# A change to a kernel

A Trainium2 kernel in Tile. Each change is traced through the code before it is run; then its result is given, and at the end why.

## The inputs

The reference program's inputs, by name, type and shape:

~~~text
x: float32 [384, 1024]
src: int32 [12672]
dst: int32 [12672]
edge_type_5: int32 [12672]
edge_type_6: int32 [12672]
L0_gnn_edge_type_weights: float32 [4]
L0_gnn_wq: float32 [1024, 1024]
L0_gnn_bq: float32 [1024]
L0_gnn_wk: float32 [1024, 1024]
L0_gnn_bk: float32 [1024]
L0_gnn_wv: float32 [1024, 1024]
L0_gnn_bv: float32 [1024]
L0_gnn_wiq: float32 [1024, 1024]
L0_gnn_biq: float32 [1024]
L0_gnn_wik: float32 [1024, 1024]
L0_gnn_bik: float32 [1024]
L0_gnn_wiv: float32 [1024, 1024]
L0_gnn_biv: float32 [1024]
L0_gnn_wo: float32 [1024, 1024]
L0_gnn_bo: float32 [1024]
L1_gnn_w_in: float32 [1024, 768]
L1_gnn_b_in: float32 [768]
L1_gnn_basis: float32 [2, 4, 768, 768]
L1_gnn_comp: float32 [2, 6, 4]
L1_gnn_root: float32 [2, 768, 768]
L1_gnn_conv_bias: float32 [2, 768]
L1_gnn_bn_gamma: float32 [2, 768]
L1_gnn_bn_beta: float32 [2, 768]
L1_gnn_w_out: float32 [768, 1024]
L1_gnn_b_out: float32 [1024]
L1_gnn_ln_gamma: float32 [1024]
L1_gnn_ln_beta: float32 [1024]
~~~

## The kernel

This version passes the check below. Parts that the changes do not touch are left out, as marked.

~~~python
import math
from contextlib import ExitStack
import numpy as np
import concourse.bass as bass
import concourse.tile as tile
from concourse import mybir
from concourse._compat import with_exitstack
F32 = mybir.dt.float32
F16 = mybir.dt.float16
BF16 = mybir.dt.bfloat16
I32 = mybir.dt.int32
AF = mybir.ActivationFunctionType
ALU = mybir.AluOpType
P = 128
N = 384
NT = N // P
E = 12672
EC = E // P
D = 1024
KD = D // P
H = 16
HD = D // H
DC = 768
KC = DC // P
HC = DC // 2
HN = N // 2
R = 6
B = 4
L = 2
LN_EPS = 1e-5
BN_EPS = 1e-5
NEG = -1e30
MT = 4
PER = 27
PAD = MT * PER
PIECES = (0, 3, 6, 9, 12, 15, 18, 21, 24, PER)
MCELLS, ACELLS = N * N, N * R * N
BQ, BK, BV, BIQ, BIK, BIV, B_IN, CB, GAM, BET, NCOL = 0, 8, 16, 24, 32, 40, 48, 54, 66, 78, 90
R_BO, R_BOUT, R_LNG, R_LNB = range(4)
@with_exitstack
def gnn_kernel(ctx: ExitStack, tc: tile.TileContext, out, x, edges, chunks, cols, rows, small,
               wq, wk, wv, wiq, wik, wiv, wo, w_in, basis, root, w_out):
    nc = tc.nc
    PSUM = bass.MemoryType.PSUM
    ctx.enter_context(tc.manual_schedule(engines={mybir.EngineType.PE, mybir.EngineType.Pool, mybir.EngineType.SP,
                                                  mybir.EngineType.DVE}))
    const = ctx.enter_context(tc.tile_pool(name="const", bufs=1))
    wpool = ctx.enter_context(tc.tile_pool(name="wpool", bufs=5))
    keep = ctx.enter_context(tc.tile_pool(name="keep", bufs=1))
    tiny = ctx.enter_context(tc.tile_pool(name="tiny", bufs=4))
    tables = ctx.enter_context(tc.tile_pool(name="tables", bufs=1, space=bass.MemoryType.DRAM))
    psum = ctx.enter_context(tc.tile_pool(name="psum", bufs=1, space=PSUM))
    ring = list(range(8))
    def bank(i, name):
        return psum.tile([P, 512], F32, tag=f"bank{i}", name=name)
    def next_bank(name, among=range(8)):
        i = next(i for i in ring if i in among)
        ring.remove(i)
        ring.append(i)
        return bank(i, name)
    def wload(src, name):
        w = wpool.tile([P, *src.shape[1:]], F32, tag="w", name=name)
        nc.sync.dma_start(w, src)
        return w
    turn = [0]
    def evacuate(dst, src, bias=None, relu=False):
        turn[0] ^= 1
        if turn[0]:
            if relu:
                nc.scalar.activation(dst, src, AF.Relu, bias=0.0 if bias is None else bias)
            elif bias is not None:
                nc.scalar.activation(dst, src, AF.Identity, bias=bias)
            else:
                nc.scalar.copy(dst, src)
        elif relu:
            if bias is None:
                nc.vector.tensor_scalar(dst, src, 0.0, None, ALU.max)
            else:
                nc.vector.tensor_scalar(dst, src, bias, 0.0, ALU.add, ALU.max)
        elif bias is not None:
            nc.vector.tensor_scalar(dst, src, bias, None, ALU.add)
        else:
            nc.vector.tensor_copy(dst, src)
    x_sb = keep.tile([P, NT, D], F32, name="x_sb")
    for t in range(NT):
        nc.sync.dma_start(x_sb[:, t, :], x[t * P:(t + 1) * P, :])
    cols_sb = const.tile([P, NCOL], F32, name="cols_sb")
    nc.scalar.dma_start(cols_sb, cols)
    small_sb = const.tile([P, 52], F32, name="small_sb")
    jp = const.tile([P, P], I32, name="jp")
    nc.gpsimd.iota(jp, pattern=[[1, P]], base=0, channel_multiplier=-1)
    ident = const.tile([P, P], F32, name="ident")
    nc.vector.tensor_scalar(ident, jp, 0.0, None, ALU.is_equal)
    ones = const.tile([P, P], F32, name="ones")
    nc.gpsimd.memset(ones, 1.0)
    hT = keep.tile([P, KD, N], F32, tag="hT", name="hT")
    mask8 = keep.tile([P, NT, N], F32, tag="mask8", name="mask8")
    def row_sums(src, n=2):
        st = tiny.tile([P, 4, 6], F32, tag="st", name="st")[:, :n, :]
        for j in range(n):
            nc.vector.bn_stats(st[:, j, :], src(j))
        return st
    def row_spread(st):
        mv = tiny.tile([P, 2], F32, tag="mv", name="mv")
        nc.vector.bn_aggr(mv, st.rearrange("p a b -> p (a b)"))
        sd = tiny.tile([P, 1], F32, tag="sd", name="sd")
        nc.vector.tensor_scalar(sd, mv[:, 1:2], LN_EPS, None, ALU.add)
        nc.scalar.activation(sd, sd, AF.Sqrt)
        return mv, sd
    def spread_of_x(t):
        return row_spread(row_sums(lambda j: x_sb[:, t, j * 512:(j + 1) * 512]))
    def norm(t, h, mv, sd, parts=1):
        nc.vector.reciprocal(sd, sd)
        for cs in np.split(np.arange(D), parts):
            cs = slice(cs[0], cs[-1] + 1)
            nc.vector.tensor_scalar(h[:, cs], x_sb[:, t, cs], mv[:, 0:1], sd, ALU.subtract, ALU.mult)
    def relu_T(dst, t, h, turns=(None, None)):
        for k in range(0, KD, 4):
            ps = next_bank("ps_h")
            for j in range(4):
                nc.tensor.transpose(ps[:, j * P:(j + 1) * P], h[:, (k + j) * P:(k + j + 1) * P], ident)
            if turns[k // 4] is not None:
                turn[0] = turns[k // 4]
            evacuate(dst[:, k:k + 4, t * P:(t + 1) * P], ps.rearrange("p (k n) -> p k n", k=4), relu=True)
    mtab = [tables.tile([MCELLS + P, 1], F32, name=f"mtab{i}") for i in range(MT)]
    atab = [tables.tile([ACELLS + P, 1], F32, name=f"atab{i}") for i in range(2)]
    keys_d = tables.tile([PAD, P], I32, name="keys_d")
    def edge_steps(ep):
        nat = ep.tile([EC, 3, P], I32, name="nat")
        nc.sync.dma_start(nat, chunks)
        edges_i = ep.tile([P, 4, EC], I32, name="edges_i")
        nc.sync.dma_start(edges_i, edges)
        none = ep.tile([P, NT * N], F32, tag="V1", name="none")
        nc.gpsimd.memset(none, 8.0 * NEG)
        zero = ep.tile([P, NT * N], F32, tag="V2", name="zero")
        nc.gpsimd.memset(zero, 0.0)
        yield
        cell_n = ep.tile([EC, P], F32, name="cell_n")
        nc.vector.scalar_tensor_tensor(cell_n, nat[:, 0, :], float(N), nat[:, 1, :], ALU.mult, ALU.add)
        keys_n = ep.tile([EC, P], I32, name="keys_n")
        nc.vector.scalar_tensor_tensor(keys_n, cell_n, 8.0, nat[:, 2, :], ALU.mult, ALU.add)
        nc.gpsimd.dma_start(keys_d[:EC], keys_n)
        own = ep.tile([P, 2, PAD], F32, name="own")
        sr = ep.tile([P, EC], F32, name="sr")
        key = ep.tile([P, EC], F32, name="key")
        nc.vector.scalar_tensor_tensor(own[:, 0, :EC], edges_i[:, 0, :], float(N), edges_i[:, 1, :], ALU.mult, ALU.add)
        nc.vector.scalar_tensor_tensor(key, own[:, 0, :EC], 8.0, edges_i[:, 3, :], ALU.mult, ALU.add)
        nc.vector.scalar_tensor_tensor(sr, edges_i[:, 0, :], float(R), edges_i[:, 3, :], ALU.mult, ALU.add)
        nc.vector.scalar_tensor_tensor(own[:, 1, :EC], sr, float(N), edges_i[:, 1, :], ALU.mult, ALU.add)
        part = ep.tile([P, 1], F32, name="part")
        nc.vector.tensor_scalar(part, jp[:, 0:1], -1.0, None, ALU.mult)
        away = ep.tile([P, 2, PAD], F32, name="away")
        for i, n in ((0, MCELLS), (1, ACELLS)):
            nc.vector.tensor_scalar(away[:, i, :EC], own[:, i, :EC], part, -1.0, ALU.subtract, ALU.mult)
            nc.vector.tensor_scalar(away[:, i, :EC], away[:, i, :EC], float(n), None, ALU.add)
        later = ep.tile([P, P], F32, name="later")
        nc.vector.tensor_scalar(later, jp, 0.0, None, ALU.is_gt)
        weigh = ep.tile([P, P], F32, name="weigh")
        nc.vector.tensor_scalar(weigh, later, 1023.0, 1.0, ALU.mult, ALU.add)
        nc.sync.dma_start(small_sb, small.to_broadcast([P, 52]))
        for i in range(MT):
            nc.sync.dma_start(mtab[i][:MCELLS, :].rearrange("(p f) o -> p (f o)", p=P), none)
        sp = ep.tile([P, 3, 4], F32, name="sp")
        nc.vector.scalar_tensor_tensor(sp[:, 0, :], small_sb[:, 0:4], -1.0, small_sb[:, 0:4], ALU.mult, ALU.min)
        nc.scalar.activation(sp[:, 0, :], sp[:, 0, :], AF.Exp)
        nc.vector.tensor_scalar(sp[:, 0, :], sp[:, 0, :], 1.0, None, ALU.add)
        nc.scalar.activation(sp[:, 0, :], sp[:, 0, :], AF.Ln)
        nc.vector.scalar_tensor_tensor(sp[:, 1, :], small_sb[:, 0:4], 0.0, sp[:, 0, :], ALU.max, ALU.add)
        nc.vector.tensor_scalar(sp[:, 2, :], sp[:, 1, :], 8.0, None, ALU.mult)
        code = ep.tile([P, EC], I32, name="code")
        nc.vector.tensor_scalar(code, edges_i[:, 2, :], 3.0, None, ALU.add)
        nc.vector.tensor_scalar(code, code, 3, None, ALU.bitwise_and)
        pick = ep.tile([P, EC], F32, name="pick")
        m_val = const.tile([P, EC], F32, name="m_val")
        nc.vector.tensor_scalar(m_val, code, 0.0, sp[:, 2, 0:1], ALU.is_equal, ALU.mult)
        for k in range(1, 4):
            nc.vector.tensor_scalar(pick, code, float(k), sp[:, 2, k:k + 1], ALU.is_equal, ALU.mult)
            nc.vector.tensor_tensor(m_val, m_val, pick, ALU.add)
        count = const.tile([P, 2, PAD], F32, name="count")
        at = const.tile([P, 2, PAD], I32, name="at")
        def tables_in(r):
            return MT if r < EC - (MT - 1) * PER else MT - 1
        def find_cells(p):
            r0, r1 = PIECES[p:p + 2]
            nt = tables_in(r0)
            keys, cells = [ep.tile([P, MT * 3, P], I32, tag=tag, name=tag, bufs=bufs)[:, :nt * (r1 - r0)]
                           for tag, bufs in (("keys", 3), ("cells", 1))]
            nc.sync.dma_start(keys.rearrange("p (j c) n -> p j (c n)", j=nt),
                              keys_d.rearrange("(j c) n -> j (c n)", j=MT)[None, :nt, r0 * P:r1 * P]
                              .to_broadcast([P, nt, (r1 - r0) * P]))
            nc.vector.tensor_scalar(cells, keys, 3, None, ALU.logical_shift_right)
            def rounds(v):
                return v.rearrange("p (j c) -> p j c", j=MT)[:, :nt, r0:r1]
            def find(i, row, mine, times, least):
                for n in range(nt * (r1 - r0)):
                    c = n // (r1 - r0) * PER + r0 + n % (r1 - r0)
                    same = ep.tile([P, P], F32, tag="same", name="same", bufs=2)
                    nc.vector.scalar_tensor_tensor(same, row[:, n, :], mine[:, c:c + 1], times,
                                                   ALU.is_equal, ALU.mult, accum_out=count[:, i, c:c + 1])
                off = ep.tile([P, MT, 3], F32, tag="off", name="off", bufs=2)[:, :nt, :]
                nc.vector.scalar_tensor_tensor(off, rounds(count[:, i, :]), least, rounds(away[:, i, :]),
                                               ALU.is_ge, ALU.mult)
                nc.vector.tensor_tensor(rounds(at[:, i, :]), off, rounds(own[:, i, :]), ALU.add)
            find(0, cells, own[:, 0, :], later, 1.0)
            return lambda: find(1, keys, key, weigh, 1024.0)
        def put_mask(c):
            nc.gpsimd.indirect_dma_start(mtab[c // PER][:, :], bass.IndirectOffsetOnAxis(at[:, 0, c:c + 1], 0),
                                         m_val[:, c:c + 1], None)
        def put_count():
            i, c = next(counts)
            nc.gpsimd.indirect_dma_start(atab[0 if i < 9 else i % 2][:, :],
                                         bass.IndirectOffsetOnAxis(at[:, 1, c:c + 1], 0),
                                         count[:, 1, c:c + 1], None, compute_op=ALU.add)
        def clear(i, r):
            nc.sync.dma_start(atab[i][:ACELLS, :].rearrange("(r p f) o -> r p (f o)", p=P, r=R)[r], zero)
        counts = enumerate(j * PER + r for r in range(PER) for j in range(tables_in(r)))
        def put_rounds(p):
            for r in range(*PIECES[p:p + 2]):
                for j in range(tables_in(r)):
                    put_mask(j * PER + r)
                for _ in range(r // 14):
                    put_count()
        rest = [find_cells(p) for p in range(3)]
        put_rounds(0)
        put_rounds(1)
        for find_more in rest:
            find_more()
        for step in range(2, 18):
            yield
            for i in {5: (0,), 6: (1,), 7: (2, 3), 8: (4, 5)}.get(step, (step - 4,) if 10 <= step < 16 else ()):
                clear(i // R, i % R)
            if step in (6, 8, 10, 12, 14, 16):
                find_cells(step // 2)()
            for p in {3: (2,), 9: (3,), 10: (4,), 11: (5,), 16: (6, 7), 17: (8,)}.get(step, ()):
                put_rounds(p)
        yield
        for i in range(EC - 13):
            put_count()
            if i == 1:
                V = [mask8] + [ep.tile([P, NT, N], F32, tag=f"V{j}", name=f"V{j}") for j in range(1, MT)]
                for v, tab in zip(V, mtab):
                    nc.gpsimd.dma_start(v, tab[:MCELLS, :].rearrange("(t p d) o -> p t (d o)", p=P, t=NT))
                for v in V[1:]:
                    given = ep.tile([P, NT, N], F32, tag="given", name="given")
                    nc.vector.tensor_scalar(given, v, 4.0 * NEG, None, ALU.is_gt)
                    nc.vector.copy_predicated(mask8, given.bitcast(I32), v)
                for n in range(NT):
                    blk = mask8[:, n, n * P:(n + 1) * P]
                    bare = ep.tile([P, P], F32, tag="bare", name="bare", bufs=2)
                    nc.vector.scalar_tensor_tensor(bare, blk, 4.0 * NEG, ident, ALU.is_lt, ALU.mult)
                    nc.vector.copy_predicated(blk, bare.bitcast(I32), sp[:, 2, 3:4].to_broadcast([P, P]))
    A = None
    def mix(l, r, At, bs=range(B)):
        for b in bs:
            w = small_sb[:, 4 + (l * R + r) * B + b:][:, :1]
            if r == 0:
                nc.scalar.activation(At[:, b], A[:, r], AF.Identity, scale=w)
            else:
                nc.vector.scalar_tensor_tensor(At[:, b], A[:, r], w, At[:, b], ALU.mult, ALU.add)
    sums = {}
    def add_up(r):
        sums[r] = late.tile([P, N], F32, tag="sum", name="sum", bufs=2)
        nc.gpsimd.tensor_tensor(sums[r], A[:, r, 0, :], A[:, r, 1, :], ALU.add)
        nc.gpsimd.tensor_tensor(sums[r], sums[r], A[:, r, 2, :], ALU.add)
    def add_tables(tab, *rs):
        for r in rs:
            nc.gpsimd.dma_start(A[:, r], tab[r], accum_op=ALU.add)
    def share(r):
        ps = next_bank("ps_cnt", ring[1:])
        nc.tensor.matmul(ps[:, :N], ones, sums[r], start=True, stop=True)
        rn = late.tile([P, N], F32, tag="rn", name="rn", bufs=2)
        nc.vector.tensor_scalar(rn, ps[:, :N], 1.0, None, ALU.max)
        nc.vector.reciprocal(rn, rn)
        nc.gpsimd.tensor_tensor(A[:, r], A[:, r], rn[:, None, :].to_broadcast([P, NT, N]), ALU.mult)
        if r + 2 < R:
            add_up(r + 2)
    with ExitStack() as inner:
        ap = inner.enter_context(tc.tile_pool(name="attn", bufs=2))
        def act_tile(name):
            return ap.tile([P, KD, N], F32, tag="T", name=name, bufs=4)
        def quarter(X, i, j):
            return X[:, i * 4:i * 4 + 4, j * HN:(j + 1) * HN]
        def node_sum(T, i, X, dst):
            a, b = {1: (quarter(X, 0, 1), quarter(X, 0, 0)), 2: (quarter(X, 1, 1), T.get(1)),
                    3: (quarter(X, 1, 1), quarter(X, 0, 1)), 4: (quarter(X, 1, 0), T.get(2))}[i]
            nc.vector.tensor_tensor(dst, a, b, ALU.subtract)
            T[i] = dst
        def output_sums(a, S):
            for i, x, y, op in ((0, a[1][0], a[1][1], ALU.add), (1, S[:, 0], a[0][0], ALU.subtract),
                                (2, a[0][0], a[1][0], ALU.subtract), (3, a[0][1], S[:, 1], ALU.subtract)):
                nc.vector.tensor_tensor(S[:, i], x, y, op)
            return S
        def multiply(ps, a, b, start=False):
            for k in range(4):
                nc.tensor.matmul(ps, a[:, k, :], b[:, k, :], start=start and k == 0, stop=(k == 3),
                                 skip_group_check=not start)
        def open_banks(name):
            pb, pc, pa = [next_bank(name)[:, :HN] for _ in range(3)]
            return pa, pb, pc
        def project(w, src, bias, name, on_part=None):
            dst = act_tile(name)
            for part in range(4):
                wt_ = wload(w[part], f"w_{name}")
                ps = [next_bank(f"ps_{name}") for _ in range(2)]
                cuts = (slice(0, HN), slice(HN, N)) if src is hT and part == 0 else (slice(0, N),)
                for c in cuts:
                    for o in range(2):
                        for k in range(KD):
                            nc.tensor.matmul(ps[o][:, c], wt_[:, k, o * P:(o + 1) * P], src[:, k, c],
                                             start=(k == 0 and c.start == 0), stop=(k == KD - 1 and c.stop == N),
                                             skip_group_check=True)
                for o in range(2):
                    oc = part * 2 + o
                    nc.scalar.activation(dst[:, oc, :], ps[o][:, :N], AF.Identity,
                                         bias=cols_sb[:, bias + oc:bias + oc + 1])
                if on_part:
                    on_part(part)
                fill(1)
            return dst
        def fill(n):
            for _ in range(n):
                if next(steps, "end") == "end":
                    break
        boB = ap.tile([P, D], F32, name="boB", bufs=1)
        with tc.tile_pool(name="edge", bufs=1, side="right") as ep:
            xn = ap.tile([P, NT, D], F32, tag="T", name="xn", bufs=4)
            with tc.manual_schedule(engines={mybir.EngineType.Activation}):
                def norm_on_act(t, mv, sd):
                    nc.vector.reciprocal(sd, sd)
                    off = tiny.tile([P, 1], F32, tag="off1", name="off1")
                    nc.vector.scalar_tensor_tensor(off, mv[:, 0:1], -1.0, sd, ALU.mult, ALU.mult)
                    nc.scalar.activation(xn[:, t, :], x_sb[:, t, :], AF.Identity, bias=off, scale=sd)
                half = lambda t: lambda j: x_sb[:, t, j * 512:(j + 1) * 512]
                ms0 = row_spread(row_sums(half(0)))
                st1 = row_sums(half(1))
                norm_on_act(0, *ms0)
                ms1 = row_spread(st1)
                st2 = row_sums(half(2))
                norm_on_act(1, *ms1)
                ms2 = row_spread(st2)
                relu_T(hT, 0, xn[:, 0, :], (0, 0))
                norm(2, xn[:, 2, :], *ms2, parts=2)
                relu_T(hT, 1, xn[:, 1, :], (1, 0))
                relu_T(hT, 2, xn[:, 2, :], (1, 0))
            steps = edge_steps(ep)
            q = project(wq, hT, BQ, "q")
            T = {}
            def sum_tile(i):
                return ep.tile([P, 4, HN], F32, tag=f"T{i}", name="T")
            plan = [(*i, part) for i in (("k", wk, BK), ("k2", wik, BIK), ("v", wv, BV)) for part in range(4)]
            loaded, S = [], []
            def prepare():
                name, w, _, part = plan[len(loaded)]
                wt_ = wload(w[part], f"w_{name}")
                loaded.append([[wt_[:, i * 4:i * 4 + 4, o * P:(o + 1) * P] for i in range(2)] for o in range(2)])
                S.append(output_sums(loaded[-1], ep.tile([P, 4, 4, P], F32, tag="S", name="S", bufs=2)))
            def at_the_end(part):
                if part == 3:
                    for i in (1, 2, 3, 4):
                        node_sum(T, i, hT, sum_tile(i))
                    prepare()
            q2 = project(wiq, q, BIQ, "q2", at_the_end)
            ctx.enter_context(tc.manual_schedule(engines={mybir.EngineType.Activation}))
            made = {}
            rest = lambda: None
            for n, (name, w, bias, part) in enumerate(plan):
                src = made["k"] if name == "k2" else hT
                if part == 0:
                    dst = made[name] = act_tile(name)
                if n + 1 < len(plan):
                    prepare()
                if n == 2:
                    nc.sync.dma_start(boB, rows[R_BO:R_BO + 1, :].to_broadcast([P, D]))
                if n < 10:
                    fill(1)
                a, s = loaded[n], S[n]
                pa, pb, pc = open_banks(f"ps_{name}")
                quads = [[dst[:, 2 * part + o, j * HN:(j + 1) * HN] for j in range(2)] for o in range(2)]
                bs = [cols_sb[:, bias + 2 * part + o:][:, :1] for o in range(2)]
                multiply(pa, a[0][0], quarter(src, 0, 0), True)
                multiply(pc, s[:, 0], T[1], True)
                nc.scalar.activation(quads[0][0], pa, AF.Identity, bias=bs[0])
                nc.scalar.activation(quads[1][1], pc, AF.Identity, bias=bs[1])
                rest()
                multiply(pa, s[:, 1], T[2])
                nc.scalar.activation(quads[0][1], pa, AF.Identity, bias=bs[0])
                multiply(pb, a[0][1], quarter(src, 1, 0), True)
                nc.vector.tensor_tensor(quads[0][0], quads[0][0], pb, ALU.add)
                ends = part == 3 and name != "v"
                follow = dst if name == "k" else hT
                if ends:
                    node_sum(T, 1, follow, sum_tile(1))
                multiply(pa, s[:, 2], T[3])
                nc.vector.tensor_tensor(quads[1][1], quads[1][1], pa, ALU.add)
                multiply(pc, s[:, 3], quarter(src, 1, 1))
                nc.vector.tensor_tensor(quads[0][1], quads[0][1], pc, ALU.add)
                if ends:
                    node_sum(T, 2, follow, sum_tile(2))
                    node_sum(T, 3, follow, sum_tile(3))
                def rest(pa=pa, a=a, t=T[4], out=quads[1][0], b=bs[1], follow=follow if ends else None):
                    multiply(pa, a[1][1], t)
                    nc.scalar.activation(out, pa, AF.Identity, bias=b)
                    if follow is not None:
                        node_sum(T, 4, follow, sum_tile(4))
                if name == "v" and part < NT:
                    nc.vector.tensor_tensor(x_sb[:, part, :], x_sb[:, part, :], boB, ALU.add)
            rest()
            k2, v = made["k2"], made["v"]
            v2 = ap.tile([P, NT, D], F32, tag="T", name="v2", bufs=4)
            def second_v(half, t, w):
                ps = next_bank("ps_v2", (4, 5, 6, 7))
                for k in range(KD):
                    nc.tensor.matmul(ps, v[:, k, t * P:(t + 1) * P], w[k // 4][:, k % 4, :],
                                     start=(k == 0), stop=(k == KD - 1))
                return lambda: nc.scalar.copy(v2[:, t, half * 512:(half + 1) * 512], ps)
            for half in range(2):
                w = [wload(wiv[half, j], "w_v2") for j in range(2)]
                for t in range(NT - 2 * half):
                    second_v(half, t, w)()
            fill(1000)
        late = ctx.enter_context(tc.tile_pool(name="late", bufs=1, side="right"))
        soft_stack = ExitStack()
        soft = soft_stack.enter_context(tc.tile_pool(name="soft", bufs=1, side="right"))
        At = late.tile([P, B, NT, N], F32, name="At")
        A = late.tile([P, R, NT, N], F32, tag="A", name="A")
        prA = keep.tile([P, KD, N], F32, tag="hT", name="prA")
        prB = soft.tile([P, KD, N], F32, name="prB")
# ... lines 428 to 430 left out
        STEPS = (H // 2) * NT
        def pair(g):
            return g // NT, g % NT
        def probs(g):
            i = g % 8
            return (prA if i < 4 else prB)[:, 2 * (i % 4):2 * (i % 4) + 2, :]
        score = {}
        def scores(g):
            hc, t = pair(g)
            score[g] = [bank(g % 2 * 2 + j, "ps_s") for j in range(2)]
            for j in range(2):
                ho = slice(j * HD, (j + 1) * HD)
                nc.tensor.matmul(score[g][j][:, :N], q2[ho, hc, t * P:(t + 1) * P], k2[ho, hc, :],
                                 start=True, stop=True)
        total = {}
        def exponents(g):
            t = g % NT
            total[g] = tiny.tile([P, 2], F32, tag="total", name="total")
            tops = tiny.tile([P, 2], F32, tag="top", name="top")
            s = []
            for j, ps in enumerate(score.pop(g)):
                s.append(soft.tile([P, N], F32, tag="s", name="s", bufs=4))
                nc.vector.tensor_tensor_reduce(s[j], ps[:, :N], mask8[:, t, :], -scale, 3.0e38,
                                               ALU.add, ALU.min, tops[:, j:j + 1])
            for j in range(2):
                nc.scalar.activation(probs(g)[:, j, :], s[j], AF.Exp, bias=tops[:, j:j + 1], scale=-1.0,
                                     accum_out=total[g][:, j:j + 1])
        def normalise(g):
            inv = tiny.tile([P, 2], F32, tag="inv", name="inv")
            nc.vector.reciprocal(inv, total.pop(g))
            for j in range(2):
                nc.vector.tensor_scalar(probs(g)[:, j, :], probs(g)[:, j, :], inv[:, j:j + 1], None, ALU.mult)
        def turned(g):
            return At[:, g % 4, 0:2, :]
        def turn_probs(g):
            p, m = pair(g)
            for j in range(2):
                ps = next_bank("ps_pT", (4, 5, 6))
                for t in range(NT):
                    nc.tensor.transpose(ps[:, t * P:(t + 1) * P], probs(NT * p + t)[:, j, m * P:(m + 1) * P], ident)
                (nc.scalar.copy if j else nc.vector.tensor_copy)(turned(g)[:, j, :], ps[:, :N])
        pso = {}
        def gather(g):
            p, m = pair(g)
            if m == 0:
                pso[p] = bank(7, "ps_o")
            for j in range(2):
                h = 2 * p + j
                nc.tensor.matmul(pso[p][j * HD:(j + 1) * HD, :N], v2[:, m, h * HD:(h + 1) * HD], turned(g)[:, j, :],
                                 start=(m == 0), stop=(m == NT - 1))
            if m == NT - 1:
                nc.scalar.activation(attT[:, p, :], pso.pop(p)[:, :N], AF.Identity, bias=cols_sb[:, BIV + p:BIV + p + 1])
        def multiply_o(ps, t, half, ks):
            for k in ks:
                nc.tensor.matmul(ps, attT[:, k, t * P:(t + 1) * P], w_o[half][k // 4][:, k % 4, :],
                                 start=(k == 0), stop=(k == KD - 1))
        LEAD = 5
# ... lines 488 to 500 left out
        for g in range(STEPS + 1):
# ... lines 502 to 510 left out
            if g == STEPS:
                ps_y = [next_bank("ps_y", range(7)) for _ in range(2)]
                multiply_o(ps_y[0], 0, 0, range(KD - 1))
            if g > 0:
                gather(g - 1)
            if f + 2 == STEPS:
                w_x = [act_tile("w_x") for _ in range(2)]
                for half in range(2):
                    nc.sync.dma_start(w_x[half], w_in[half])
                tabs = [tab[:ACELLS, :].rearrange("(t p r d) o -> r p t (d o)", p=P, r=R, t=NT) for tab in atab]
                w_first = [wload(basis[0, 0, part], "w_c") for part in range(3)]
                w_first += [wload(basis[0, 1, part], "w_c") for part in range(2)]
                for r in range(R):
                    nc.sync.dma_start(A[:, r], tabs[0][r])
                add_tables(tabs[1], 0, 1, 2)
                add_up(0)
                add_up(1)
                add_tables(tabs[1], 3, 4, 5)
        soft_stack.close()
        xtp = ctx.enter_context(tc.tile_pool(name="xtp", bufs=2, side="right"))
        spare = xtp.tile([P, 3, 4, HN], F32, tag="XT", name="spare")
        XT = xtp.tile([P, KC, N], F32, tag="XT", name="XT")
        T4 = keep.tile([P, 4, HN], F32, tag="mask8", name="T4")
        T = {}
        S = At.rearrange("p b t n -> p (b t n)")
        S = [S[:, i * 2048:(i + 1) * 2048].rearrange("p (i k o) -> p i k o", i=4, k=4) for i in range(2)]
        a = [[[w_x[oc // 3][:, i * 4:i * 4 + 4, oc % 3 * P:(oc % 3 + 1) * P] for i in range(2)]
              for oc in (2 * p, 2 * p + 1)] for p in range(3)]
        h2T = keep.tile([P, KD, N], F32, tag="hT", name="h2T")
        xn = ap.tile([P, NT, D], F32, tag="T", name="xn", bufs=4)
        for t in range(NT):
            last = t == NT - 1
            for half in range(2):
                hs = slice(half * 512, (half + 1) * 512)
                if last and half:
                    for j in range(2):
                        ps = next_bank("ps_y")[:, :256]
                        cs = slice(j * 256, (j + 1) * 256)
                        for k in range(KD):
                            nc.tensor.matmul(ps, attT[:, k, t * P:(t + 1) * P], w_o[1][k // 4][:, k % 4, cs],
                                             start=(k == 0), stop=(k == KD - 1))
                        add_y(512 + j * 256, ps)
                    continue
                if t:
                    ps = next_bank("ps_y")
                    multiply_o(ps, t, half, range(KD))
                else:
                    ps = ps_y[half]
                    if half == 0:
                        multiply_o(ps_y[1], 0, 1, range(KD - 1))
                    multiply_o(ps, 0, half, [KD - 1])
                if half == 0:
                    st = tiny.tile([P, 4, 6], F32, tag="st", name="st")
                def add_y(c0, ps):
                    cs = slice(c0, c0 + ps.shape[1])
                    nc.vector.tensor_tensor(x_sb[:, t, cs], ps, x_sb[:, t, cs], ALU.add)
                    for c in range(c0, cs.stop, 256):
                        nc.vector.bn_stats(st[:, c // 256, :], x_sb[:, t, c:c + 256])
                add_y(half * 512, ps)
            norm(t, xn[:, t, :], *row_spread(st), parts=2 if last else 1)
            if not last:
                output_sums(a[t], S[t])
            if t:
                relu_T(h2T, t - 1, xn[:, t - 1, :])
        banks = [open_banks("ps_x") for _ in range(2)]
        def first_products(p):
            pa, pb, _ = banks[p]
            multiply(pa, a[p][0][0], quarter(h2T, 0, 0), True)
            multiply(pb, a[p][0][1], quarter(h2T, 1, 0), True)
        first_products(0)
        relu_T(h2T, NT - 1, xn[:, NT - 1, :], (0, 1))
        first_products(1)
        for i in (1, 2, 3):
            node_sum(T, i, h2T, spare[:, i - 1])
        node_sum(T, 4, h2T, T4)
        rest = lambda: None
        for p in range(3):
            s = S[p % 2]
# ... lines 589 to 594 left out
            def add_up_quad(quad, ps):
                nc.vector.tensor_tensor(quad, quad, ps, ALU.add)
                nc.scalar.activation(quad, quad, AF.Relu)
            nc.scalar.activation(quads[0][0], pa, AF.Identity, bias=bs[0])
            add_up_quad(quads[0][0], pb)
            multiply(pc, s[:, 0], T[1], True)
            nc.scalar.activation(quads[1][1], pc, AF.Identity, bias=bs[1])
            rest()
            multiply(pa, s[:, 1], T[2])
            nc.scalar.activation(quads[0][1], pa, AF.Identity, bias=bs[0])
# ... lines 605 to 608 left out
            if p == 0:
                output_sums(a[2], S[0])
            def rest(pa=pa, x=a[p][1][1], quad=quads[1][0], b=bs[1]):
                multiply(pa, x, T[4])
                nc.scalar.activation(quad, pa, AF.Relu, bias=b)
        rest()
    with tc.tile_pool(name="conv", bufs=1) as cp:
        def block(X, n, i):
            return X.rearrange("p (c i) n -> p i c n", i=2)[:, i, :, n * P:(n + 1) * P]
        def node_sums(X):
            S = cp.tile([P, 4, 3, P], F32, tag="S", name="S")
            for i, a, b, op in ((0, block(X, 1, 0), block(X, 1, 1), ALU.add), (1, S[:, 0], block(X, 0, 0), ALU.subtract),
                                (2, block(X, 0, 0), block(X, 1, 0), ALU.subtract),
                                (3, block(X, 0, 1), S[:, 1], ALU.subtract)):
                nc.vector.tensor_tensor(S[:, i], a, b, op)
            return S
        def weight_sums(w):
            T13 = keep.tile([P, 3, 2, HC], F32, tag="hT", name="T13")
            T2 = keep.tile([P, 3, HC], F32, tag="mask8", name="T2")
            for c in range(3):
                nc.vector.tensor_tensor(T13[:, c], w[c][:, :, HC:], w[c][:, 0, :].rearrange("p (o d) -> p o d", o=2),
                                        ALU.subtract)
                nc.vector.tensor_tensor(T2[:, c], w[c][:, 1, HC:], T13[:, c, 0], ALU.subtract)
            return T13[:, :, 0], T2, T13[:, :, 1]
        def last_sums(w, T2):
            T4 = cp.tile([P, 3, HC], F32, tag="T4", name="T4")
            for c in range(3):
                nc.vector.tensor_tensor(T4[:, c], w[c][:, 1, :HC], T2[:, c], ALU.subtract)
            return T4
        w_first = [w_first[:3], w_first[3:]]
        def load_basis(l, b):
            w = w_first.pop(0) if w_first else []
            return w + [wload(basis[l, b, part], "w_c") for part in range(len(w), 3)]
        def shares(*rs):
            return lambda: [share(r) for r in rs]
        def mixes(l, r, *bs):
            return lambda: mix(l, r, At, bs)
# ... lines 646 to 655 left out
        def go_between(*site):
            between.pop(site, lambda: None)()
        S = node_sums(XT)
        w = load_basis(0, 0)
        T = weight_sums(w)
        for l in range(L):
            H_ = []
            rest = lambda: None
            for b in range(B):
                H_.append(cp.tile([P, NT, DC], F32, tag="H", name="H", bufs=4))
# ... lines 666 to 668 left out
                def times(ps, x, y, start=False):
                    for c in range(3):
                        nc.tensor.matmul(ps, x[:, c], y(c), start=start and c == 0, stop=(c == 2),
                                         skip_group_check=not start)
# ... lines 673 to 692 left out
                nc.vector.tensor_tensor(hs[1][1], hs[1][1], pa, ALU.add)
                def rest(pa=pa, X=XT, T4=T4, dst=hs[1][0]):
                    times(pa, block(X, 1, 1), lambda c: T4[:, c])
                    nc.scalar.copy(dst, pa)
                if b + 1 < B:
                    w = load_basis(l, b + 1)
                    T = weight_sums(w)
                go_between(l, b, 4)
            w = [wload(root[l, part], "w_c") for part in range(3)]
            XN = xtp.tile([P, KC, N], F32, tag="XT", name="XN")
# ... lines 703 to 711 left out
            else:
                rowsB = late.tile([P, 3, D], F32, tag="A", name="rowsB")
                for j, r in enumerate((R_BOUT, R_LNG, R_LNB)):
                    nc.scalar.dma_start(rowsB[:, j, :], rows[r:r + 1, :].to_broadcast([P, D]))
            def add_neighbours(o, bs):
                for b in bs:
                    for n in range(NT):
                        nc.tensor.matmul(pr[o], H_[b][:, n, o * P:(o + 1) * P], At[:, b, n, :],
                                         start=False, stop=(b == B - 1 and n == NT - 1))
            for o in range(KC):
                add_neighbours(o, (0, 1))
            for o in range(KC):
# ... lines 724 to 726 left out
                u = cp.tile([P, N], F32, tag="u", name="u", bufs=2)
                nc.scalar.activation(u, ps, AF.Relu, bias=cols_sb[:, CB + c:CB + c + 1])
                nc.vector.tensor_tensor(XN[:, o, :], u, XT[:, o, :], ALU.add)
                st = tiny.tile([P, 6], F32, tag="stb", name="stb")
                nc.vector.bn_stats(st, XN[:, o, :])
                mv = tiny.tile([P, 2], F32, tag="mvb", name="mvb")
                nc.vector.bn_aggr(mv, st)
                sc = tiny.tile([P, 3], F32, tag="sc", name="sc")
# ... lines 735 to 741 left out
                if o == 2 and l + 1 < L:
                    T = weight_sums(w)
            XT = XN
            if l + 1 < L:
                S = node_sums(XT)
# ... lines 747 to 749 left out
        for t in range(NT):
            hf = cp.tile([P, NT * DC], F32, tag="H", name="hf", bufs=4)[:, :D]
# ... lines 752 to 760 left out
            st = tiny.tile([P, 4, 6], F32, tag="st", name="st")
# ... lines 762 to 773 left out
def _by_outputs(w, n):
    *lead, i, o = w.shape
    w = w.reshape(*lead, i // P, P, n, o // n)
    m = len(lead)
    return w.transpose(*range(m), m + 2, m + 1, m, m + 3)
def _by_rows(w, n):
    *lead, i, o = w.shape
    w = w.reshape(*lead, n, i // P // n, P, o)
    m = len(lead)
    return w.transpose(*range(m), m, m + 2, m + 1, m + 3)
def _by_inputs(w):
    i, o = w.shape
    return w.reshape(2, i // P // 2, P, 2, o // 2).transpose(3, 0, 2, 1, 4)
def _column(v):
    return v.reshape(-1, P).T
def kernel(**inputs):
# ... lines 790 to 793 left out
    chunks = np.stack([a[k].reshape(EC, P) for k in ("src", "dst", "edge_type_6")], axis=1)
# ... lines 795 to 798 left out
    small = np.concatenate([g0("edge_type_weights"), g1("comp").reshape(-1)])
# ... lines 800 to 813 left out
    args = [nc.dram_tensor(k, v.shape, mybir.dt.from_np(v.dtype), kind="ExternalInput").ap()
            for k, v in arrays.items()]
    out = nc.dram_tensor("out", (N, D), F32, kind="ExternalOutput").ap()
# ... lines 817 to 820 left out
~~~

## The check

Each version is built for the chip and then run in the instruction-level simulator with its race detector on. The run must end, and the outputs must be finite and agree with the reference within bounds. A version can fail by a data race, a semaphore race, a deadlock, NaN or inf, wrong values, a read of memory that it has not written, or a refusal by the build. The simulator fills memory that was never written with NaN and refuses most reads of bytes that still belong to an earlier tile. Tile gives a tile its slot at its first write; tiles of one tag take their slots in the order in which the code first writes them, while other ready work may be reordered; a deadlock over slots is found when the kernel is built.

## Change 1, to the kernel above

~~~diff
--- before.py
+++ after.py
@@ -33,7 +33,8 @@
 MT = 4
 PER = 27
 PAD = MT * PER
-PIECES = (0, 3, 6, 9, 12, 15, 18, 21, 24, PER)
+DEALT = 7
+PIECES = (0, 1, 3, 6, 9, 12, 15, 18, 21, 24, PER)
 MCELLS, ACELLS = N * N, N * R * N
 BQ, BK, BV, BIQ, BIK, BIV, B_IN, CB, GAM, BET, NCOL = 0, 8, 16, 24, 32, 40, 48, 54, 66, 78, 90
 R_BO, R_BOUT, R_LNG, R_LNB = range(4)
@@ -84,6 +85,10 @@
     x_sb = keep.tile([P, NT, D], F32, name="x_sb")
     for t in range(NT):
         nc.sync.dma_start(x_sb[:, t, :], x[t * P:(t + 1) * P, :])
+    nat = const.tile([EC, 3, P], I32, name="nat")
+    nc.sync.dma_start(nat, chunks)
+    cell_n = const.tile([EC, P], F32, name="cell_n")
+    keys_n = const.tile([EC, P], I32, name="keys_n")
     cols_sb = const.tile([P, NCOL], F32, name="cols_sb")
     nc.scalar.dma_start(cols_sb, cols)
     small_sb = const.tile([P, 52], F32, name="small_sb")
@@ -94,6 +99,9 @@
     ones = const.tile([P, P], F32, name="ones")
     nc.gpsimd.memset(ones, 1.0)
     hT = keep.tile([P, KD, N], F32, tag="hT", name="hT")
+    ps = next_bank("ps_warm")
+    for _ in range(22):
+        nc.tensor.matmul(ps[:, :P], ones, ones, start=True, stop=True)
     mask8 = keep.tile([P, NT, N], F32, tag="mask8", name="mask8")
     def row_sums(src, n=2):
         st = tiny.tile([P, 4, 6], F32, tag="st", name="st")[:, :n, :]
@@ -126,8 +134,6 @@
     atab = [tables.tile([ACELLS + P, 1], F32, name=f"atab{i}") for i in range(2)]
     keys_d = tables.tile([PAD, P], I32, name="keys_d")
     def edge_steps(ep):
-        nat = ep.tile([EC, 3, P], I32, name="nat")
-        nc.sync.dma_start(nat, chunks)
         edges_i = ep.tile([P, 4, EC], I32, name="edges_i")
         nc.sync.dma_start(edges_i, edges)
         none = ep.tile([P, NT * N], F32, tag="V1", name="none")
@@ -135,11 +141,6 @@
         zero = ep.tile([P, NT * N], F32, tag="V2", name="zero")
         nc.gpsimd.memset(zero, 0.0)
         yield
-        cell_n = ep.tile([EC, P], F32, name="cell_n")
-        nc.vector.scalar_tensor_tensor(cell_n, nat[:, 0, :], float(N), nat[:, 1, :], ALU.mult, ALU.add)
-        keys_n = ep.tile([EC, P], I32, name="keys_n")
-        nc.vector.scalar_tensor_tensor(keys_n, cell_n, 8.0, nat[:, 2, :], ALU.mult, ALU.add)
-        nc.gpsimd.dma_start(keys_d[:EC], keys_n)
         own = ep.tile([P, 2, PAD], F32, name="own")
         sr = ep.tile([P, EC], F32, name="sr")
         key = ep.tile([P, EC], F32, name="key")
@@ -197,7 +198,7 @@
                     same = ep.tile([P, P], F32, tag="same", name="same", bufs=2)
                     nc.vector.scalar_tensor_tensor(same, row[:, n, :], mine[:, c:c + 1], times,
                                                    ALU.is_equal, ALU.mult, accum_out=count[:, i, c:c + 1])
-                off = ep.tile([P, MT, 3], F32, tag="off", name="off", bufs=2)[:, :nt, :]
+                off = ep.tile([P, MT, 3], F32, tag="off", name="off", bufs=2)[:, :nt, :r1 - r0]
                 nc.vector.scalar_tensor_tensor(off, rounds(count[:, i, :]), least, rounds(away[:, i, :]),
                                                ALU.is_ge, ALU.mult)
                 nc.vector.tensor_tensor(rounds(at[:, i, :]), off, rounds(own[:, i, :]), ALU.add)
@@ -218,11 +219,11 @@
             for r in range(*PIECES[p:p + 2]):
                 for j in range(tables_in(r)):
                     put_mask(j * PER + r)
-                for _ in range(r // 14):
+                if r >= DEALT:
                     put_count()
-        rest = [find_cells(p) for p in range(3)]
-        put_rounds(0)
-        put_rounds(1)
+        rest = [find_cells(p) for p in range(4)]
+        for p in range(3):
+            put_rounds(p)
         for find_more in rest:
             find_more()
         for step in range(2, 18):
@@ -230,11 +231,11 @@
             for i in {5: (0,), 6: (1,), 7: (2, 3), 8: (4, 5)}.get(step, (step - 4,) if 10 <= step < 16 else ()):
                 clear(i // R, i % R)
             if step in (6, 8, 10, 12, 14, 16):
-                find_cells(step // 2)()
-            for p in {3: (2,), 9: (3,), 10: (4,), 11: (5,), 16: (6, 7), 17: (8,)}.get(step, ()):
+                find_cells(step // 2 + 1)()
+            for p in {3: (3,), 9: (4,), 10: (5,), 11: (6,), 16: (7, 8), 17: (9,)}.get(step, ()):
                 put_rounds(p)
         yield
-        for i in range(EC - 13):
+        for i in range(EC - PER + DEALT):
             put_count()
             if i == 1:
                 V = [mask8] + [ep.tile([P, NT, N], F32, tag=f"V{j}", name=f"V{j}") for j in range(1, MT)]
@@ -262,9 +263,6 @@
         sums[r] = late.tile([P, N], F32, tag="sum", name="sum", bufs=2)
         nc.gpsimd.tensor_tensor(sums[r], A[:, r, 0, :], A[:, r, 1, :], ALU.add)
         nc.gpsimd.tensor_tensor(sums[r], sums[r], A[:, r, 2, :], ALU.add)
-    def add_tables(tab, *rs):
-        for r in rs:
-            nc.gpsimd.dma_start(A[:, r], tab[r], accum_op=ALU.add)
     def share(r):
         ps = next_bank("ps_cnt", ring[1:])
         nc.tensor.matmul(ps[:, :N], ones, sums[r], start=True, stop=True)
@@ -297,7 +295,7 @@
         def open_banks(name):
             pb, pc, pa = [next_bank(name)[:, :HN] for _ in range(3)]
             return pa, pb, pc
-        def project(w, src, bias, name, on_part=None):
+        def project(w, src, bias, name, on_part=None, on_start=None):
             dst = act_tile(name)
             for part in range(4):
                 wt_ = wload(w[part], f"w_{name}")
@@ -309,6 +307,8 @@
                             nc.tensor.matmul(ps[o][:, c], wt_[:, k, o * P:(o + 1) * P], src[:, k, c],
                                              start=(k == 0 and c.start == 0), stop=(k == KD - 1 and c.stop == N),
                                              skip_group_check=True)
+                        if on_start:
+                            on_start = on_start()
                 for o in range(2):
                     oc = part * 2 + o
                     nc.scalar.activation(dst[:, oc, :], ps[o][:, :N], AF.Identity,
@@ -331,19 +331,22 @@
                     nc.vector.scalar_tensor_tensor(off, mv[:, 0:1], -1.0, sd, ALU.mult, ALU.mult)
                     nc.scalar.activation(xn[:, t, :], x_sb[:, t, :], AF.Identity, bias=off, scale=sd)
                 half = lambda t: lambda j: x_sb[:, t, j * 512:(j + 1) * 512]
-                ms0 = row_spread(row_sums(half(0)))
-                st1 = row_sums(half(1))
-                norm_on_act(0, *ms0)
-                ms1 = row_spread(st1)
+                norm_on_act(0, *row_spread(row_sums(half(0))))
+                ms1 = row_spread(row_sums(half(1)))
+                nc.vector.scalar_tensor_tensor(cell_n, nat[:, 0, :], float(N), nat[:, 1, :], ALU.mult, ALU.add)
+                norm_on_act(1, *ms1)
                 st2 = row_sums(half(2))
-                norm_on_act(1, *ms1)
+                nc.vector.scalar_tensor_tensor(keys_n, cell_n, 8.0, nat[:, 2, :], ALU.mult, ALU.add)
+                nc.gpsimd.dma_start(keys_d[:EC], keys_n)
                 ms2 = row_spread(st2)
                 relu_T(hT, 0, xn[:, 0, :], (0, 0))
                 norm(2, xn[:, 2, :], *ms2, parts=2)
                 relu_T(hT, 1, xn[:, 1, :], (1, 0))
-                relu_T(hT, 2, xn[:, 2, :], (1, 0))
             steps = edge_steps(ep)
-            q = project(wq, hT, BQ, "q")
+            def last_chunk():
+                with tc.manual_schedule(engines={mybir.EngineType.Activation}):
+                    relu_T(hT, 2, xn[:, 2, :], (1, 0))
+            q = project(wq, hT, BQ, "q", on_start=last_chunk)
             T = {}
             def sum_tile(i):
                 return ep.tile([P, 4, HN], F32, tag=f"T{i}", name="T")
@@ -520,12 +523,14 @@
                 tabs = [tab[:ACELLS, :].rearrange("(t p r d) o -> r p t (d o)", p=P, r=R, t=NT) for tab in atab]
                 w_first = [wload(basis[0, 0, part], "w_c") for part in range(3)]
                 w_first += [wload(basis[0, 1, part], "w_c") for part in range(2)]
+                for r in range(2):
+                    nc.sync.dma_start(A[:, r], tabs[0][r])
                 for r in range(R):
-                    nc.sync.dma_start(A[:, r], tabs[0][r])
-                add_tables(tabs[1], 0, 1, 2)
-                add_up(0)
-                add_up(1)
-                add_tables(tabs[1], 3, 4, 5)
+                    nc.gpsimd.dma_start(A[:, r], tabs[1][r], accum_op=ALU.add)
+                    if r + 2 < R:
+                        nc.gpsimd.dma_start(A[:, r + 2], tabs[0][r + 2])
+                    if 0 < r < 3:
+                        add_up(r - 1)
         soft_stack.close()
         xtp = ctx.enter_context(tc.tile_pool(name="xtp", bufs=2, side="right"))
         spare = xtp.tile([P, 3, 4, HN], F32, tag="XT", name="spare")
~~~

### Trace

1. The diff, hunk by hunk.
   - `PIECES` becomes 0, 1, 3, 6, 9, … 27, which is ten pieces; `DEALT = 7`.
   - `nat`, `cell_n`, `keys_n` move from the edge pool to `const`, and the load of `nat` moves to the start.
   - A warm-up of 22 matmuls of `ones` goes into one bank from `next_bank`.
   - The old `nat` load and key arithmetic leave `edge_steps`.
   - `off` is cut to `[:, :nt, :r1 - r0]`.
   - `put_rounds` deals one count per round from 7 on, in place of `r // 14`.
   - `rest` holds `find_cells(p) for p in range(4)`, formerly 3, and rounds 0 to 2 of the pieces are put.
   - The step tables shift by one piece; the tail loop runs `EC - PER + DEALT`.
   - `add_tables` goes away.
   - `project` gains `on_start`; the norm order changes and the third `relu_T` moves into `last_chunk`.
   - Table loads of `A` are split between SP and Pool.

2. Coverage of the pieces. p0 is round 0, p1 is 1–2, p2 is 3–5, p3 is 6–8, p4 is 9–11, and p9 is 24–26. Finds happen at p0–p3 in the first step, then `step // 2 + 1` for 6, 8, 10, 12, 14, 16 gives 4 to 9. Puts follow at 3:(3), 9:(4), 10:(5), 11:(6), 16:(7, 8), 17:(9). Each mask put comes after its find, and all ten pieces appear once.

3. Shapes for p0: nt = 4 and r1 - r0 = 1, so `keys` is cut to 4 columns. `rounds(...)` gives [P, 4, 1], and `off` is now [P, 4, 1]. For p9, nt = 3 and `off` is [P, 3, 3]. The new slice closes the shape question.

4. Count total: rounds 7 to 26 deal 20; the tail deals 99 - 27 + 7 = 79; the sum is 99 = EC. The number agrees; the time of the first ones is taken up in step 8.

5. Moved keys. `nat` is loaded into all EC partitions before `cell_n` is computed. `cell_n` is written before `keys_n`, and `keys_n` before `nc.gpsimd.dma_start(keys_d[:EC], keys_n)`. `find_cells` runs later through `steps`, so `keys_d` has its writer first. The reads stop at column 99 because the fourth table takes only rounds below 18 (81 + 18 = 99). The growth in `const` is 1536 + 512 + 512 = 2560 bytes per partition, which is small.

6. Slots in the edge pool. Is every tile that the first step holds given room? The line reads `for tag, bufs in (("keys", 3), ("cells", 1))`, and the diff leaves it as it is. `find_cells(p)` writes `keys` by `nc.sync.dma_start`, shifts it into `cells` on DVE, runs `find(0, cells, …)`, and returns `lambda: find(1, keys, key, weigh, 1024.0)`. The last read of `keys` is inside that lambda.
   - p = 0: `keys` takes slot 0; its lambda is kept.
   - p = 1: slot 1; lambda kept.
   - p = 2: slot 2; lambda kept. The old list stopped here, with 3 tiles for 3 slots.
   - p = 3: a fourth `keys` tile, whose first write is the SP DMA. It needs a slot, and the oldest is p0's, free only after p0's `find(1, …)` has read it.

7. Can p0's `find(1, …)` run before? It is issued by `for find_more in rest: find_more()`, which stands after the list is complete and after `put_rounds`. DVE is in `manual_schedule(engines={PE, Pool, SP, DVE})`, so DVE keeps the written order. On DVE the written order is `tensor_scalar(cells, keys, 3, …)` for p3, then `find(0, …)` for p3, then `find(1, …)` for p0. The p3 shift reads what the p3 DMA writes; that DMA waits for p0's slot; the slot is released by instructions on DVE behind the p3 shift. The cycle is DVE shift p3 → SP DMA p3 → release of p0's `keys` → DVE `find(1)` p0 → DVE shift p3. Reordering cannot break it, since DVE is not free. `cells` with one slot does not help or hurt: its readers finish inside each `find_cells`. Different sizes do not give more room, since one tag shares its 3 slots.

8. Timing of early counts. Round 7 lies in p3, put at step 3, so `put_count` with i = 0 and 1 accumulates into `atab[0]` there. `clear` for `atab[0]` starts at step 5 and ends at step 8. Those adds would go onto cells never written and then be wiped. Rounds 15–17 at step 11 give i = 8, 9, 10, and i = 9 goes to `atab[1]`, whose clears run from step 10 to step 15. This is a second fault, but one met only in a run, whereas the cycle in step 7 precedes any run.

9. Warm-up matmuls: `ones` is written by `nc.gpsimd.memset` before them, and each uses `start=True` on [P, 128] of one bank. Nothing reads the result. The ring turns by one; `bank(...)` users share the tags, so Tile orders them.

10. `last_chunk` is called after the o = 0 products of the first cut, 0:192 of `hT`, which need only chunks 0 and 1 (columns 0–255). The second cut starts at 192 and comes after chunk 2 is written. `relu_T` takes two further banks, distinct from the two in `ps`. `on_start` becomes None after the call, so it fires once. The second cut has start=False onto columns whose bits the first matmul cleared; the Trainium skill's PSUM page says that such a matmul overwrites. This place closes.

11. Loads of `A`: r = 0, 1 come by SP, and r + 2 by Pool one trip ahead of its accumulate. `add_up(0)` comes at r = 1 and `add_up(1)` at r = 2, each after its accumulate. A DMA issued later is not ordered by its queue, as the DMA page warns, but these are Tile accesses to the same bytes of `A`, for which Tile places the waits.

12. Weighing: the certain fault is the fourth live `keys` tile against three slots with DVE and SP held in written order. It holds on every schedule and is met when slots are assigned, before a value is computed. The early counts of step 8 rank second. The forecast is a deadlock over slots, found by the build.

Verdict before the run: it deadlocks (chance of passing: 2 in 100).

### Result

The version deadlocked.

~~~text
DeadlockException: Deadlock detected!
Tile keys_391 (needed by I-393, InstDMACopy from kernel.py::189) is waiting for a slot of tag 'keys' (without tag= or offset=, a tile's tag is its name) of pool 'edge' (bufs=3); all of that tag's slots are held by keys_322, keys_337, keys_360.
If the tiles on a line above must be live at the same time, raise bufs= for their tag or give some of them another tag.
  line 822, in kernel: with tile.TileContext(nc) as tc:
~~~

## Trying a fix

Steps 6 and 7 found it: keys_322, keys_337 and keys_360 are pieces 0 to 2, and keys_391 is piece 3, its fill I-393 stuck at bufs=3. The repair must read piece 0 earlier. Step 8 found the early counts; they need DEALT = 9.

~~~diff
--- before.py
+++ after.py
@@ -34,5 +34,5 @@
 PER = 27
 PAD = MT * PER
-DEALT = 7
+DEALT = 9
 PIECES = (0, 1, 3, 6, 9, 12, 15, 18, 21, 24, PER)
 MCELLS, ACELLS = N * N, N * R * N
@@ -222,5 +222,7 @@
                 if r >= DEALT:
                     put_count()
-        rest = [find_cells(p) for p in range(4)]
+        rest = [find_cells(p) for p in range(3)]
+        rest.pop(0)()
+        rest.append(find_cells(3))
         for p in range(3):
             put_rounds(p)
~~~

Piece 0's last read now precedes piece 3's shift on DVE, so three slots suffice and no space is added. With 9, counts 0 to 8 fall in steps 9 to 11, after the first table's clears; count 9 comes at step 16, after the second's. The total is 18 + 81 = 99. Risks left are tight edge space, the rotated banks and unprinted lines; passing is likely. Chance of passing: 85 in 100.

The patched version passed the check.

The run confirms that the patched version is built and gives right values in the simulator; it was not run on a chip. The patch cures the cycle. No run tested the new order of piece 0 with `DEALT = 7`, so the need for a later first count is by the code. "The repair must read piece 0 earlier" is too strong: the message also offers a higher bufs=, which was not tried. "They need DEALT = 9" is too strong: putting piece 3 after step 8's clears and raising the bound `i < 9` to `i < 11` would also do. Given up are two of the 20 dealt counts, and piece 3's `keys` load now waits for piece 0's `find(1, ...)`.

## Why change 1 failed

A tile's slot is free only after its last access, here its last reader, and an engine named in `manual_schedule` keeps its written order. So the release of a slot must not stand, on such an engine, behind work that needs the tile waiting for that slot. The code gives the order on DVE; the message shows only slots and the waiting tile.

Before the change `range(3)` made three tiles for three slots, and `r // 14` held the first count back until every clear of `atab[0]` was written. For those adds the rule is that a clear of a table must come before the first count that it is to keep.

On a chip. The build stops while the instructions are being ordered, so no program exists and nothing reaches a chip.

The trace in hindsight. Steps 6 and 7 decided it: four live `keys` tiles against three slots, with DVE in written order. The message confirms the count.

Step 1 is wrong where it says that "rounds 0 to 2 of the pieces are put": the loop puts pieces 0 to 2, which are rounds 0 to 5. Step 11 is false where it says the Pool load is "one trip ahead of its accumulate". `A[:, r + 2]` is loaded in trip r and accumulated in trip r + 2, so two trips ahead.

Step 8's second fault was never run alone. By the code it stands: i = 0 and 1 at step 3 precede clears at steps 5 to 8, and i = 9 at step 11 precedes the end of the clears at step 15. The patched version moves both behind the clears; its pass fits that reading but does not prove it.

To carry over. When a change adds a piece to a list of deferred closures, count the tiles of one tag that each closure keeps live against `bufs`, and check whether the engine that releases the first one is held in written order behind the use of the last.
